# A change to a kernel

A Trainium2 kernel in raw Bass. Each change is traced through the code before it is run; then its result is given, and at the end why.

## The inputs

From the reference program:

~~~python
kernel_name = 'mk_seq_preln_d1_jaxref_r4_24ad5a'
_drawn_inputs = setup_inputs
def setup_inputs(seed: int=0):
    np.random.seed(seed)
    _w = jnp.asarray
    def _L0_attn_setup():
        import jax, jax.numpy as jnp
        import numpy as np
        import math
        DIM = 256
        NUM_HEADS = 16
        HEAD_DIM = DIM // NUM_HEADS
        MAX_BIAS = 8.0
        SCALE = HEAD_DIM ** (-0.5)
        def _alibi_slopes(n):
            def pow2(n):
                start = 2.0 ** (-2.0 ** (-(math.log2(n) - 3)))
                return [start * start ** i for i in range(n)]
            if math.log2(n).is_integer():
                return pow2(n)
            c = 2 ** math.floor(math.log2(n))
            return pow2(c) + _alibi_slopes(2 * c)[0::2][:n - c]
        def _rotate_half(t):
            t1, t2 = jnp.split(t, 2, axis=-1)
            return jnp.concatenate([-t2, t1], axis=-1)
        key = jax.random.key(seed)
        k1, k2, k3, k4 = jax.random.split(key, 4)
        B, N, C = (2, 512, DIM)
        x = jax.random.normal(k1, (B, N, C), dtype=jnp.float32)
        qkv_w = jax.random.normal(k2, (3 * C, C), dtype=jnp.float32) * C ** (-0.5)
        proj_w = jax.random.normal(k3, (C, C), dtype=jnp.float32) * C ** (-0.5)
        proj_b = jax.random.normal(k4, (C,), dtype=jnp.float32) * 0.01
        slopes = jnp.asarray(np.array(_alibi_slopes(NUM_HEADS), dtype=np.float32))
        return {'x': x, 'qkv_w': qkv_w, 'proj_w': proj_w, 'proj_b': proj_b, 'slopes': slopes}
    _L0_attn_in = _L0_attn_setup()
    def _L0_ffn_setup():
        import jax, jax.numpy as jnp
        import numpy as np
        key = jax.random.key(seed)
        k1, k2, k3, k4, k5 = jax.random.split(key, 5)
        d_in, d_out, r = (256, 256, 32)
        x = jax.random.normal(k1, (8, 2048, d_in), dtype=jnp.float32)
        W = jax.random.normal(k2, (d_out, d_in), dtype=jnp.float32) * (1.0 / np.sqrt(d_in))
        b = jax.random.normal(k3, (d_out,), dtype=jnp.float32) * 0.01
        V_r = jax.random.normal(k4, (d_in, r), dtype=jnp.float32) * (1.0 / np.sqrt(d_in))
        C = jax.random.normal(k5, (d_out, r), dtype=jnp.float32) * (1.0 / np.sqrt(r))
        return {'x': x, 'W': W, 'b': b, 'V_r': V_r, 'C': C}
    _L0_ffn_in = _L0_ffn_setup()
    _d = {'L0_attn_x': _L0_attn_in['x'], 'L0_attn_qkv_w': _L0_attn_in['qkv_w'], 'L0_attn_proj_w': _L0_attn_in['proj_w'], 'L0_attn_proj_b': _L0_attn_in['proj_b'], 'L0_attn_slopes': _L0_attn_in['slopes'], 'L0_ffn_W': _L0_ffn_in['W'], 'L0_ffn_b': _L0_ffn_in['b'], 'L0_ffn_V_r': _L0_ffn_in['V_r'], 'L0_ffn_C': _L0_ffn_in['C']}
    _x0 = _d['L0_attn_x']
    _d['L0_attn_x'] = jax.random.normal(jax.random.fold_in(jax.random.key(seed), 1), (32, 512, 256), dtype=_x0.dtype)
    del _x0
    return _d
def setup_inputs(seed=0):
    import zlib
    import numpy as np
    out = dict(_drawn_inputs(seed))
    spreads = {}
    factors = {'L0_attn_proj_b': 6.307, 'L0_ffn_b': 8.0}
    for name, (base, spread) in spreads.items():
        noise = np.random.default_rng([zlib.crc32(name.encode()), seed]).standard_normal(out[name].shape)
        drawn = base * np.exp(spread * noise) if base else spread * noise
        out[name] = jnp.asarray(drawn.astype(out[name].dtype))
    for name, factor in factors.items():
        out[name] = (out[name] * factor).astype(out[name].dtype)
    return out
~~~

## The kernel

This version passes the check below. Parts that the changes do not touch are left out, as marked.

~~~python
from contextlib import ExitStack
import numpy as np
import concourse.bass as bass
from concourse import mybir
F32 = mybir.dt.float32
F32R = mybir.dt.float32r
ALU = mybir.AluOpType
ACT = mybir.ActivationFunctionType
P = 128
NB, N, C = 32, 512, 256
H, D = 16, 16
T = N // P
KC = C // P
HG = 4
G = H // HG
NH = NB * H
R_LORA = 32
MAX_BIAS = 8.0
SCALE = float(D) ** -0.5
EPS = 1e-5
LOWEST = -3.0e38
PARTS = 3
BIAS_ROWS = 4 * (T - 1)
HALF = P // 2
STEP = PARTS + 1
BIAS_ROW = PARTS
M_ROW = BIAS_ROW + STEP * BIAS_ROWS
M_ROWS = D - BIAS_ROWS
PAIRS = 4
FREE = (T - 1) * P
U_W = FREE + H * N
FIRST_SLOT = -22
END_SLOT = (NB - 1) * H + 43
def shape_constants():
# ... lines 35 to 37 left out
    sin, cos = np.sin(freqs.astype(np.float64)).astype(f), np.cos(freqs.astype(np.float64)).astype(f)
    def rows(first, second):
        a = np.stack([first.T, second.T], 0)
        return np.broadcast_to(a[None, :, :, None, :], (2, 2, D // 2, PAIRS, N)).reshape(P, N).astype(f)
    q = np.arange(P, dtype=f)[:, None]
    before = np.minimum(np.arange(P, dtype=f)[None, :] - q, 0).astype(f)
    diag = np.minimum(q - np.arange(P, dtype=f)[None, :], 0).astype(f)
    pos = np.arange(N, dtype=f)
    qpat, kpat = np.zeros((BIAS_ROWS, N), f), np.zeros((BIAS_ROWS, N), f)
    pick = np.zeros((BIAS_ROWS, 2), f)
    r = 0
    for j in range(T - 1):
        later, mine = (pos >= (j + 1) * P).astype(f), (pos // P == j).astype(f)
        for qrow, krow in ((later * (pos - j * P), -mine), (later, mine * (pos - j * P))):
            for part in range(2):
                qpat[r], kpat[r], pick[r, part] = qrow, krow, 1
                r += 1
    assert r == BIAS_ROWS
    def spread(a):
        return np.broadcast_to(a[None, :, None, :], (2, BIAS_ROWS, PAIRS, a.shape[-1])).reshape(2 * BIAS_ROWS * PAIRS, -1)
    of_head = np.zeros((2, BIAS_ROWS, PAIRS, 2 * PAIRS), f)
    for i in range(PAIRS):
        for r in range(2):
            of_head[r, :, i, 2 * i + r] = 1
    of_head = of_head.reshape(-1, 2 * PAIRS)
    spread_den = np.zeros((G, T, HG, KC, T, 2, D, HG), f)
    for g in range(G):
        for t in range(T):
            for i in range(HG):
                spread_den[g, t, i, g // 2, t, g % 2, :, i] = 1
    spread_den = spread_den.reshape(T * H, KC * T * P)
    return {"spread_den": spread_den, "rope_cos": rows(cos, cos), "rope_sin": rows(sin, -sin), "before": before, "diag": diag,
            "qpat": qpat, "kpat": spread(kpat).astype(f), "pick": np.concatenate([spread(pick), of_head], 1).astype(f), "ident": np.eye(P, dtype=f)}
def layer(nc, x, qkv_w, proj_w, proj_b, slopes, w, wb, v_r, c_r, consts, out):
    ctx = ExitStack()
    with ctx:
        def sb(name, shape, dt=F32):
            return ctx.enter_context(nc.sbuf_tensor(name, shape, dt))
        def ps(name, shape, dt=F32):
            return ctx.enter_context(nc.psum_tensor(name, shape, dt))
        def sem(name):
            return ctx.enter_context(nc.semaphore(name))
        ident = sb("ident", [P, P])
# ... lines 81 to 83 left out
        alibi = sb("alibi", [P, U_W])
        slope8 = sb("slope8", [P, H])
# ... lines 86 to 93 left out
        spread_den = sb("spread_den", [P, KC, T, P])
        no_max = spread_den[T * H:T * H + M_ROWS, 0, :, :].rearrange("x t p -> x (t p)")
        slope_of_row = sb("slope_of_row", [P, 2])
        pick = sb("pick", [P, 2 + 2 * PAIRS])
        x_in = sb("x_in", [P, T, C])
        x2t = x_in[:, :, :].rearrange("p a b -> p (a b)").rearrange("p (k n) -> p k n", k=KC)
        stats = sb("stats", [P, 2, T, 6])
# ... lines 101 to 106 left out
        raw = sb("raw", [P, N])
        rope_a = sb("rope_a", [P, 2, N])
        rope_b = sb("rope_b", [P, 2, N])
        swapped = sb("swapped", [P, 2, N])
        halves = sb("halves", [P, 2, 2, N], F32R)
        at = sb("at", [P, 2, 2, PAIRS, 2, N], F32R)
        v_one = sb("v_one", [P, 2, T, H, D + 1])
# ... lines 114 to 116 left out
        junk = sb("junk", [P, 2, N], mybir.dt.bfloat16)
        pt = sb("pt", [P, 2, T, N])
        o_sb = sb("o_sb", [P, HG, P])
        den = sb("den", [T * H, P])
        r_den = sb("r_den", [T * H, P])
        num = sb("num", [P, KC, N])
        attn_t = sb("attn_t", [P, KC, N])
        x_res = sb("x_res", [P, T, C])
        x1 = sb("x1", [P, T, C])
        x_hat2 = sb("x_hat2", [P, T, C])
        ps_s = ps("ps_s", [P, 2, N])
        ps_t = ps("ps_t", [P, T, N])
        ps_o = ps("ps_o", [P, HG, P])
        ps_misc = ps("ps_misc", [P, 512])
        weights_loaded = sem("weights_loaded")
        tables_loaded = sem("tables_loaded")
        prepared = sem("prepared")
        weights_turned = sem("weights_turned")
        proj_ordered = sem("proj_ordered")
        act_weights = sem("act_weights")
        slope_step = sem("slope_step")
        alibi_done = sem("alibi_done")
        rows_done = sem("rows_done")
        rows_placed = sem("rows_placed")
        max_cleared = sem("max_cleared")
# ... lines 142 to 164 left out
        t_done = sem("t_done")
# ... lines 166 to 183 left out
        wld2 = pt[:, 1, :, :].rearrange("p a b -> p (a b)")
        proj_nat = wld2[:, 0:512].rearrange("p (a c) -> p a c", a=2)
        proj_turn = x_hat2[:, 0:4, :].rearrange("p a b -> p (a b)")[:, 0:512] \
            .rearrange("p (a k c) -> p a k c", a=2, k=KC)
        w_nat = wld2[:, 512:1024].rearrange("p (a c) -> p a c", a=2)
        vr_nat = wld2[:, 1024:1088].rearrange("p (a c) -> p a c", a=2)
        cr_nat = wld2[:, 1088:1152].rearrange("p (a c) -> p a c", a=2)
        before = swapped[:, 1, 0:P]
        q_rows = raw[0:BIAS_ROWS, :]
        q_placed = swapped[0:BIAS_ROWS, 0, :].bitcast(F32R)
        nk = 2 * BIAS_ROWS * PAIRS
        k_rows = x1[0:nk, 0:2, :].rearrange("p a b -> p (a b)")
        k_whole = [x1[0:nk, 2:4, :].rearrange("p a b -> p (a b)"), rope_b[0:nk, 0, :]]
        k_high = [x_hat2[0:nk, 2 * f:2 * f + 2, :].rearrange("p a b -> p (a b)") for f in range(2)]
        k_low = [num[0:nk, f, :] for f in range(2)]
        k_placed = [attn_t[0:nk, f, :].bitcast(F32R) for f in range(2)]
        minus_one = rope_b[0:M_ROWS, 1, :].bitcast(F32R)
        vc_t = x_res[0:R_LORA, 0:2, :].rearrange("p a b -> p (a b)")
        flat_t = ps_t[:, :, :].rearrange("p a n -> p (a n)")
        flat_o = ps_o[:, :, :].rearrange("p a n -> p (a n)")
        weights = [
            (ident[:, :], consts["ident"]),
            (wq_nat, qkv_w.rearrange("(a p) c -> p a c", p=P)),
            (vr_nat, v_r.rearrange("(a p) c -> p a c", p=P)),
            (cr_nat, c_r.rearrange("(a p) c -> p a c", p=P)),
            (w_nat, w.rearrange("(a p) c -> p a c", p=P)),
            (proj_nat, proj_w.rearrange("(a p) c -> p a c", p=P)),
        ]
        tables = [
            (slope8[:, :], slopes.partition_broadcast(P)), (pick[0:nk, :], consts["pick"]),
            (rope_cos[:, :], consts["rope_cos"]), (rope_sin[:, :], consts["rope_sin"]),
            (before, consts["before"]), (diag[:, :], consts["diag"]),
            (spread_den[0:T * H, :, :, :].rearrange("p a b c -> p (a b c)"), consts["spread_den"]),
            (q_rows, consts["qpat"]), (k_rows, consts["kpat"]),
            (proj_bias[:, :], proj_b.partition_broadcast(P)),
            (ffn_bias[:, :], wb.partition_broadcast(P)),
        ]
        full_at, misc_free = {}, []
        def batch_at(slot, begin):
            b, off = divmod(slot - begin, H)
            return b if off == 0 and 0 <= b < NB else None
        def group_at(slot, begin):
            gg, off = divmod(slot - begin, HG)
            return gg if off == 0 and 0 <= gg < NB * G else None
        def half_at(slot, begin):
            hb, off = divmod(slot - begin, 8)
            return hb if off == 0 and 0 <= hb < 2 * NB else None
        def head_at(slot, begin):
            return slot - begin if 0 <= slot - begin < NH else None
        def operand(n, s):
            b, h = divmod(n, H)
            f, i, r = h // 8, h % 8 // 2, h % 2
            return at[r * HALF:(r + 1) * HALF, b % 2, f, i, s, :]
        def chunk_of(cc):
            b, c = divmod(cc, 4)
            return b, c // 2, c % 2
        def tensor_program():
            pe = nc.tensor
            def misc_bank():
                if misc_free:
                    emptied, count = misc_free[-1]
                    pe.wait_ge(emptied, count)
                return ps_misc[:, :]
            def misc_filled(matmul, name, emptied, count):
                matmul.then_inc(misc_full, 1)
                misc_free.append((emptied, count))
                full_at[name] = len(misc_free)
            def turn_tokens(kind, b, kc, src, ready, ready_count, done):
                bank = misc_bank()
                pe.wait_ge(ready, ready_count)
                for t in range(T):
                    ins = pe.transpose(bank[:, t * P:(t + 1) * P], src[:, t, kc * P:(kc + 1) * P], ident[:, :])
                misc_filled(ins, (kind, b, kc), done, KC * b + kc + 1)
            def project_qk(cc, kc, bank):
                b, f, s = chunk_of(cc)
                if kc == 0 and cc % 4 == 0:
                    pe.wait_ge(xt_done, KC * (b + 1))
                col = s * C + f * P
                ins = pe.matmul(bank, wqkv_t[:, kc, col:col + P], xt[:, kc, :], start=(kc == 0), stop=(kc == KC - 1))
                if kc == KC - 1:
                    misc_filled(ins, ("qk", cc), raw_done, cc + 1)
            def linear(half, bank, kind, b, u, src, weight, ready, ready_count, done):
                if u == 0 and half == 0:
                    pe.wait_ge(ready, ready_count)
                t = 2 * u + half
                for kc in range(KC):
                    ins = pe.matmul(bank[:, half * C:(half + 1) * C], src[:, kc, t * P:(t + 1) * P], weight[:, kc, :],
                                    start=(kc == 0), stop=(kc == KC - 1))
                if half == 1:
                    misc_filled(ins, (kind, b, u), done, 2 * b + u + 1)
            def max_scores(n, t):
                k = T * n + t
                if t == 0 and n == 0:
                    pe.wait_ge(rows_placed, 16 * 24)
                if t == 0 and n % H == 0:
                    pe.wait_ge(max_cleared, 32 * (n // H + 1))
                if t == 0 and n % 8 == 0:
                    pe.wait_ge(stacked, 16 * PARTS * (n // 8 + 1))
                if k >= 2:
                    pe.wait_ge(max_done, k - 1)
                pe.matmul(ps_s[:, t % 2, :], operand(n, 0)[:, t * P:(t + 1) * P], operand(n, 1),
                          start=True, stop=True).then_inc(s_done, 1)
            def exp_scores(n, j):
                if n % HG == 0 and j == 0:
                    pe.wait_ge(max_placed, 32 * (n // HG + 1))
                if j % 2 == 0 and n:
                    pe.wait_ge(exp_done, 2 * n + j // 2 - 1)
                pe.matmul(ps_t[:, j, :], operand(n, 1)[:, j * P:(j + 1) * P], operand(n, 0),
                          start=True, stop=True).then_inc(t_done, 1)
            def weighted_values(n, j):
                gg, hh = divmod(n, HG)
# ... lines 295 to 307 left out
            def max_rows(gg):
                bank = misc_bank()
                pe.wait_ge(max_split, gg + 1)
                for t in range(T):
                    ins = pe.transpose(bank[0:2 * HG, t * P:(t + 1) * P], max2[:, t, :], ident[:, :])
                misc_filled(ins, ("max", gg), max_turned, gg + 1)
            def spread_denominators(b, kc):
                bank = misc_bank()
                if kc == 0:
                    pe.wait_ge(den_done, 2 * b + 2)
                for t in range(T):
                    ins = pe.matmul(bank[:, t * P:(t + 1) * P], spread_den[0:T * H, kc, t, :], r_den[:, :],
                                    start=True, stop=True)
                misc_filled(ins, ("den", b, kc), attn_done, KC * b + kc + 1)
            pe.wait_ge(weights_loaded, 16 * len(weights))
            pe.wait_ge(proj_ordered, 1)
            for a in range(2):
# ... lines 325 to 398 left out
        def vector_program():
            dve = nc.vector
            def slope_parts():
                steps = [0]
                def then(instruction):
                    steps[0] += 1
                    instruction.then_inc(slope_step, 1)
                    dve.wait_ge(slope_step, steps[0])
                then(dve.tensor_scalar(slope8[:, :], slope8[:, :], MAX_BIAS, None, ALU.mult))
                for f in range(2):
                    mine = slope_of_row[0:nk, f:f + 1]
                    then(dve.tensor_scalar(mine, pick[0:nk, 2:3], slope8[0:nk, 8 * f:8 * f + 1], None, ALU.mult))
                    for h in range(1, 8):
                        then(dve.scalar_tensor_tensor(out=mine, in0=pick[0:nk, 2 + h:3 + h],
                                                      scalar=slope8[0:nk, 8 * f + h:8 * f + h + 1], in1=mine,
                                                      op0=ALU.mult, op1=ALU.add))
                dve.tensor_copy(q_placed, q_rows)
                dve.memset(minus_one.bitcast(F32), -1.0)
                for f in range(2):
                    then(dve.tensor_scalar(k_whole[f], k_rows, slope_of_row[0:nk, f:f + 1], None, ALU.mult))
                    then(dve.tensor_copy(k_high[f].bitcast(F32R), k_whole[f]))
                    then(dve.tensor_tensor(k_low[f], k_whole[f], k_high[f], ALU.subtract))
                    then(dve.tensor_scalar(k_high[f], k_high[f], pick[0:nk, 0:1], None, ALU.mult))
                    dve.scalar_tensor_tensor(out=k_placed[f], in0=k_low[f], scalar=pick[0:nk, 1:2], in1=k_high[f],
                                             op0=ALU.mult, op1=ALU.add).then_inc(rows_done, 1)
            def ln_stats(b, src, ln, bn, tokens):
                for t in tokens:
                    ins = dve.bn_stats(stats[:, ln, t, :], src[:, t, :])
                if T - 1 in tokens:
                    ins.then_inc(bn, 1)
            def ln_mean_var(b, ln, bn, aggr):
                dve.wait_ge(bn, b + 1)
                dve.nop(nofuse=True)
                for t in range(T):
                    ins = dve.bn_aggr(mean_var[:, ln, t, :], stats[:, ln, t, :])
                ins.then_inc(aggr, 1)
            def row_maximum(n, t):
                gg, hh = divmod(n, HG)
                h, k = n % H, T * n + t
                if hh == 0 and t == 0 and gg >= 2:
                    dve.wait_ge(max_split, gg - 1)
                if n < H and t == 0:
                    dve.wait_ge(alibi_done, h + 1)
                dve.wait_ge(s_done, k + 1)
                dve.nop(nofuse=True)
                off = FREE + h * N - t * P
                dve.tensor_tensor_reduce(junk[:, t % 2, :], ps_s[:, t % 2, :], alibi[:, off:off + N], 1.0, LOWEST,
                                         ALU.add, ALU.max, row_max[:, gg % 2, t, hh:hh + 1]).then_inc(max_done, 1)
            def diagonal_bias(n, pair):
                h = n % H
                dve.wait_ge(t_done, T * n + 2 * pair + 2)
                whole = ps_t[:, :, :]
                blocks = bass.AP(whole.tensor, whole.offset + 2 * pair * (N + P), [[T * N, P], [N + P, 2], [1, P]])
                table = diag[:, :].rearrange("p (o q) -> p o q", o=1).broadcast_to([P, 2, P])
                dve.scalar_tensor_tensor(out=blocks, in0=table, scalar=slope8[:, h:h + 1], in1=blocks,
                                         op0=ALU.mult, op1=ALU.add).then_inc(diag_done, 1)
            def denominators(b, half):
                if half == 0:
                    dve.wait_ge(den_placed, 16 * G * (b + 1))
                    if b:
                        dve.wait_ge(misc_full, full_at["den", b - 1, KC - 1])
                mine = slice(half * HALF, (half + 1) * HALF)
                dve.reciprocal(r_den[:, mine], den[:, mine]).then_inc(den_done, 1)
            def divide(b, kc):
                dve.wait_ge(misc_full, full_at["den", b, kc])
                if kc == 0:
                    dve.wait_ge(num_placed, 16 * T * G * (b + 1))
                    if b:
                        dve.wait_ge(x1_done, 2 * b)
                dve.tensor_tensor(attn_t[:, kc, :], ps_misc[:, :], num[:, kc, :], ALU.mult).then_inc(attn_done, 1)
            def add_linear(kind, b, u, dst, other, other_ready, done):
                dve.wait_ge(misc_full, full_at[kind, b, u])
                if u == 0:
                    dve.wait_ge(other_ready, b + 1)
                bank = ps_misc[:, :]
                two = slice(2 * u, 2 * u + 2)
                dve.tensor_tensor(dst[:, two, :], bank.rearrange("p (t c) -> p t c", t=2),
                                  other[:, two, :], ALU.add).then_inc(done, 1)
            dve.memset(alibi[:, :], 0.0)
            dve.memset(v_one[:, :, :, :, :], 1.0)
            dve.memset(minus_half[:, :], -0.5)
            dve.memset(eps[:, :], EPS)
            dve.memset(ones[:, :], 1.0)
            dve.memset(no_max, 0.0)
            dve.wait_ge(x_loaded, 16)
            ln_stats(0, x_in, 0, bn_done, range(T))
            ln_mean_var(0, 0, bn_done, aggr_done)
            dve.wait_ge(weights_loaded, 16 * len(weights))
            for a in range(2):
                for kc in range(KC):
                    for g in range(2):
                        col = kc * P + g * HALF
                        src = proj_nat[:, a, col:col + HALF].rearrange("p (i d) -> p d i", i=HG)
                        dst = proj_turn[:, a, kc, g * HALF:(g + 1) * HALF].rearrange("p (d i) -> p d i", i=HG)
                        ins = dve.tensor_copy(dst, src)
            ins.then_inc(proj_ordered, 1)
# ... lines 495 to 510 left out
            for slot in range(FIRST_SLOT, END_SLOT):
                n, n7 = head_at(slot, 0), head_at(slot, 7)
                if slot == FIRST_SLOT:
                    dve.wait_ge(tables_loaded, 16 * len(tables))
                    slope_parts()
                for h in range(H):
                    if slot == h // 4 - 13:
                        dve.tensor_scalar(alibi[:, FREE + h * N:FREE + h * N + P], before, slope8[:, h:h + 1],
                                          None, ALU.mult).then_inc(alibi_done, 1)
                for half in range(2):
                    if n is not None:
# ... lines 522 to 552 left out
        def scalar_program():
            act = nc.scalar
            def copy_turned(kind, b, kc, dst, done):
                act.wait_ge(misc_full, full_at[kind, b, kc])
                act.copy(dst[:, kc, :], ps_misc[:, :]).then_inc(done, 1)
            def place_v(b, u):
                act.wait_ge(misc_full, full_at["v", b, u])
                if b >= 2:
                    act.wait_ge(pv_done, H * (b - 1))
                dst = v_one[:, b % 2, 2 * u:2 * u + 2, :, :].rearrange("p t h e -> p (t h) e")[:, :, 0:D]
                act.copy(dst, ps_misc[:, :].rearrange("p (x d) -> p x d", d=D)).then_inc(v_staged, 1)
            def place_max(gg, r):
                b, g = divmod(gg, G)
                first = 2 * (g % 2)
                row = r * HALF + M_ROW
                dst = at[row:row + STEP + 1:STEP, b % 2, g // 2, first:first + 2, 0, :]
                act.wait_ge(max_turned, gg + 1)
                act.dma_start(dst.bitcast(F32), max_t[4 * r:4 * r + 4, :].bitcast(F32)).then_inc(max_placed, 16)
            def exponentials(n, pair):
                h = n % H
                act.wait_ge(diag_done, 2 * n + pair + 1)
                if pair == 0 and n >= 2:
                    act.wait_ge(pv_done, n - 1)
                act.activation(pt[:, h % 2, 2 * pair:2 * pair + 2, :], ps_t[:, 2 * pair:2 * pair + 2, :],
                               ACT.Exp).then_inc(exp_done, 1)
            act.wait_ge(weights_turned, 1)
            act.copy(proj_t[:, 1, :], ps_s[:, 1, 0:C]).then_inc(act_weights, 1)
            for slot in range(FIRST_SLOT, END_SLOT):
                n7 = head_at(slot, 7)
                gg = group_at(slot, 12)
                if gg is not None:
                    act.wait_ge(pv_done, HG * (gg + 1))
                    if gg:
                        act.wait_ge(num_placed, 16 * T * gg)
                        act.wait_ge(den_placed, 16 * gg)
                    act.copy(o_sb[:, :, :], ps_o[:, :, :]).then_inc(o_copied, 1)
                b = batch_at(slot, -14)
                if b is not None:
# ... lines 591 to 595 left out
                if gg is not None:
                    act.wait_ge(misc_full, full_at["max", gg])
                    if gg:
                        act.wait_ge(max_placed, 32 * gg)
                    act.copy(max_t[:, :], ps_misc[0:2 * HG, :]).then_inc(max_turned, 1)
                if n7 is not None:
                    exponentials(n7, 0)
# ... lines 603 to 605 left out
                if cc is not None:
                    act.wait_ge(misc_full, full_at["qk", cc])
                    if cc:
                        act.wait_ge(rope_done, cc)
                    else:
                        act.wait_ge(rows_done, 2)
                    act.copy(raw[:, :], ps_misc[:, :]).then_inc(raw_done, 1)
                for u in range(2):
                    b = batch_at(slot, (-3, 0)[u])
# ... lines 615 to 620 left out
                if b is not None:
                    act.wait_ge(xhat_done, min(b + 4, NB))
                    copy_turned("x2t", b, 0, x2t, x2t_done)
                if n7 is not None:
# ... lines 625 to 628 left out
                if hb is not None:
                    act.wait_ge(qk_done, 2 * hb + 2)
                    if hb:
                        act.wait_ge(stacked, 16 * PARTS * hb)
                    for s in range(2):
                        act.copy(halves[:, s, 0, :], rope_a[:, s, :]).then_inc(high_done, 1)
        def pool_program():
            pool = nc.gpsimd
            def over_channels(column):
                return column.rearrange("p (t o) -> p t o", o=1).broadcast_to([P, T, C])
            def inverse_deviation(b, ln, aggr, veps, rs):
                pool.wait_ge(aggr, b + 1)
                pool.tensor_tensor(var_eps[:, ln, :], mean_var[:, ln, :, 1], eps[:, :], ALU.add).then_inc(veps, 1)
                pool.wait_ge(veps, b + 1)
                pool.tensor_tensor(rstd[:, ln, :], var_eps[:, ln, :], minus_half[:, :], ALU.pow).then_inc(rs, 1)
            def normalise(b, src, dst, ln, rs, mid, done):
                pool.wait_ge(rs, b + 1)
                pool.tensor_tensor(dst[:, :, :], src[:, :, :], over_channels(mean_var[:, ln, :, 0]),
                                   ALU.subtract).then_inc(mid, 1)
                pool.wait_ge(mid, b + 1)
                pool.tensor_tensor(dst[:, :, :], dst[:, :, :], over_channels(rstd[:, ln, :]),
                                   ALU.mult).then_inc(done, 1)
            def over_tokens(bias):
                return bias[:, :].rearrange("p (o c) -> p o c", o=1).broadcast_to([P, T, C])
            def split_max(gg):
                pool.wait_ge(max_done, HG * T * (gg + 1))
                if gg:
                    pool.wait_ge(max_turned, gg)
                one = ones[:, :].rearrange("p (a b c) -> p a b c", a=1, b=1).broadcast_to([P, T, 2, 2])
                src = row_max[:, gg % 2, :, :].rearrange("p t (i r) -> p t r i", r=2)
                dst = max2[:, :, :].rearrange("p t (r e i) -> p t r e i", r=2, e=2)
                pool.tensor_tensor(dst[:, :, :, 0, :].bitcast(F32R), src, one, ALU.mult).then_inc(max_high, 1)
                pool.wait_ge(max_high, gg + 1)
                pool.tensor_tensor(dst[:, :, :, 1, :], src, dst[:, :, :, 0, :], ALU.subtract).then_inc(max_split, 1)
            inverse_deviation(0, 0, aggr_done, veps_done, rstd_done)
            normalise(0, x_in, x_hat, 0, rstd_done, centred, xhat_done)
            pool.wait_ge(tables_loaded, 16 * len(tables))
            for slot in range(FIRST_SLOT, END_SLOT):
                gg = group_at(slot, 4)
                if gg is not None:
                    split_max(gg)
                cc = group_at(slot, -12)
                if cc is not None:
                    hb, q_or_k = divmod(cc, 2)
                    pool.wait_ge(raw_done, cc + 1)
                    if hb:
                        pool.wait_ge(swap_done, 64 * hb)
                        pool.wait_ge(low_done, 2 * hb)
                    else:
                        pool.wait_ge(rows_placed, 16 * 24)
                    pool.tensor_tensor(rope_b[:, q_or_k, :], raw[:, :], rope_sin[:, :], ALU.mult) \
                        .then_inc(turned_done, 1)
                    pool.tensor_tensor(rope_a[:, q_or_k, :], raw[:, :], rope_cos[:, :], ALU.mult) \
                        .then_inc(rope_done, 1)
                b = batch_at(slot, 33)
# ... lines 684 to 694 left out
                if hb is not None:
                    for s in range(2):
                        pool.wait_ge(high_done, 2 * hb + s + 1)
                        pool.tensor_tensor(halves[:, s, 1, :], rope_a[:, s, :], halves[:, s, 0, :].bitcast(F32),
                                           ALU.subtract).then_inc(low_done, 1)
                b = batch_at(slot, -18)
                if b:
# ... lines 702 to 720 left out
        def sync_program():
            sp = nc.sync
            def stack(hb, part, q_low, k_low):
                b, f = divmod(hb, 2)
                whole = halves[:, :, :, :]
                src = bass.AP(whole.tensor, whole.offset + q_low * N,
                              [[4 * N, P], [(2 + k_low - q_low) * N, 2], [1, N]]).bitcast(F32)
                sp.dma_start(at[part::STEP, b % 2, f, :, :, :].bitcast(F32).rearrange("x i s n -> x (i s) n"), src) \
                    .then_inc(stacked, 16)
            def clear_max(b):
                zeros = no_max.rearrange("x (o n) -> x o n", o=1).broadcast_to([M_ROWS, KC * PAIRS, N])
                for r in range(2):
                    row = r * HALF + M_ROW
                    dst = at[row:(r + 1) * HALF:STEP, b % 2, :, :, 0, :].bitcast(F32)
                    sp.dma_start(dst.rearrange("x f i n -> x (f i) n"), zeros).then_inc(max_cleared, 16)
            def place_bias_rows():
                sp.wait_ge(rows_done, 2)
                for buf in range(2):
                    for f in range(2):
                        for r in range(2):
                            row = r * HALF + BIAS_ROW
                            sp.dma_start(at[row:row + STEP * BIAS_ROWS:STEP, buf, f, :, 1, :].bitcast(F32),
                                         k_placed[f][r * (nk // 2):(r + 1) * (nk // 2), :].bitcast(F32)) \
                                .then_inc(rows_placed, 16)
                            sp.dma_start(at[row:row + STEP * BIAS_ROWS:STEP, buf, f, :, 0, :].bitcast(F32),
                                         q_placed.bitcast(F32).rearrange("x (o n) -> x o n", o=1)
                                         .broadcast_to([BIAS_ROWS, PAIRS, N])).then_inc(rows_placed, 16)
                            row = r * HALF + M_ROW
                            sp.dma_start(at[row:(r + 1) * HALF:STEP, buf, f, :, 1, :].bitcast(F32),
                                         minus_one.bitcast(F32).rearrange("x (o n) -> x o n", o=1)
                                         .broadcast_to([M_ROWS, PAIRS, N])).then_inc(rows_placed, 16)
            sp.dma_start(x_in[:, :, :], x[0].rearrange("(t p) c -> p t c", p=P)).then_inc(x_loaded, 16)
            for dst, src in weights:
                sp.dma_start(dst, src).then_inc(weights_loaded, 16)
            for slot in range(FIRST_SLOT, END_SLOT):
                b = batch_at(slot, -22)
# ... lines 757 to 761 left out
                if slot == FIRST_SLOT:
                    for dst, src in tables:
                        sp.dma_start(dst, src).then_inc(tables_loaded, 16)
                if slot == FIRST_SLOT + 1:
                    place_bias_rows()
                b = batch_at(slot, 42)
                if b is not None:
                    sp.wait_ge(y_done, 2 * (b + 1))
                    sp.dma_start(out[b].rearrange("(t p) c -> p t c", p=P), y[:, :, :]).then_inc(stored, 16)
                b = batch_at(slot, 17)
                if b is not None:
                    if b:
                        sp.wait_ge(x1_done, 2 * b)
                    sp.dma_start(x_res[:, :, :], x[b].rearrange("(t p) c -> p t c", p=P)).then_inc(res_loaded, 16)
                gg = group_at(slot, 12)
                if gg is not None:
# ... lines 778 to 781 left out
                    sp.wait_ge(o_copied, gg + 1)
                    sp.dma_start(den[g * T * HG:(g + 1) * T * HG, :], o_sb[D::32, :, :]).then_inc(den_placed, 16)
                    for t in range(T):
                        sp.dma_start(num[(g % 2) * HALF:(g % 2 + 1) * HALF, g // 2, t * P:(t + 1) * P],
                                     o_sb[32 * t:32 * t + D, :, :]).then_inc(num_placed, 16)
                hb = half_at(slot, -8)
                if hb is not None:
                    sp.wait_ge(turned_done, 2 * hb + 2)
                    if hb:
                        sp.wait_ge(qk_done, 2 * hb)
                    else:
                        sp.wait_ge(rows_placed, 16 * 24)
                        sp.wait_ge(alibi_done, H)
                    for r in range(2):
                        for e in range(2):
                            row, other = r * HALF + e * 32, r * HALF + (1 - e) * 32
                            sp.dma_start(swapped[row:row + 32, :, :], rope_b[other:other + 32, :, :]) \
                                .then_inc(swap_done, 16)
                hb = half_at(slot, -5)
                if hb is not None:
                    if hb >= 4:
                        sp.wait_ge(t_done, T * 8 * (hb - 3))
                    if hb % 2 == 0:
                        if hb >= 4:
                            sp.wait_ge(t_done, T * 8 * (hb - 2))
                        clear_max(hb // 2)
                    sp.wait_ge(high_done, 2 * hb + 2)
                    stack(hb, 0, 0, 0)
# ... lines 810 to 818 left out
_INS = ["L0_attn_x", "L0_attn_qkv_w", "L0_attn_proj_w", "L0_attn_proj_b", "L0_attn_slopes",
        "L0_ffn_W", "L0_ffn_b", "L0_ffn_V_r", "L0_ffn_C"]
def kernel(**inputs):
# ... lines 822 to 826 left out
    arrays, args, consts = {}, [], {}
    for name in _INS:
        a = _np.ascontiguousarray(inputs[name])
        arrays[f"in_{name}_dram"] = a
        args.append(nc.dram_tensor(f"in_{name}_dram", a.shape, _mybir.dt.from_np(a.dtype),
                                   kind="ExternalInput").ap())
    for name, a in shape_constants().items():
        a = _np.ascontiguousarray(a)
        arrays[f"const_{name}_dram"] = a
        consts[name] = nc.dram_tensor(f"const_{name}_dram", a.shape, _mybir.dt.from_np(a.dtype),
                                      kind="ExternalInput").ap()
    out = nc.dram_tensor("out_dram", (NB, N, C), _mybir.dt.float32, kind="ExternalOutput").ap()
# ... lines 839 to 842 left out
~~~

## The check

Each version is built for the chip and then run in the instruction-level simulator with its race detector on. The run must end, and the outputs must be finite and agree with the reference within bounds. A version can fail by a data race, a semaphore race, a deadlock, NaN or inf, wrong values, a read of memory that it has not written, or a refusal by the build. The simulator fills memory that was never written with NaN and refuses most reads of bytes that still belong to an earlier tile.

## Change 1, to the kernel above

~~~diff
--- before.py
+++ after.py
@@ -43,8 +43,8 @@
     before = np.minimum(np.arange(P, dtype=f)[None, :] - q, 0).astype(f)
     diag = np.minimum(q - np.arange(P, dtype=f)[None, :], 0).astype(f)
     pos = np.arange(N, dtype=f)
-    qpat, kpat = np.zeros((BIAS_ROWS, N), f), np.zeros((BIAS_ROWS, N), f)
-    pick = np.zeros((BIAS_ROWS, 2), f)
+    qpat, kpat = np.zeros((D, N), f), np.zeros((D, N), f)
+    pick = np.zeros((D, 2), f)
     r = 0
     for j in range(T - 1):
         later, mine = (pos >= (j + 1) * P).astype(f), (pos // P == j).astype(f)
@@ -53,13 +53,15 @@
                 qpat[r], kpat[r], pick[r, part] = qrow, krow, 1
                 r += 1
     assert r == BIAS_ROWS
+    kpat[BIAS_ROWS:], pick[BIAS_ROWS:, 0] = -1, 1
     def spread(a):
-        return np.broadcast_to(a[None, :, None, :], (2, BIAS_ROWS, PAIRS, a.shape[-1])).reshape(2 * BIAS_ROWS * PAIRS, -1)
-    of_head = np.zeros((2, BIAS_ROWS, PAIRS, 2 * PAIRS), f)
+        return np.broadcast_to(a[None, :, None, :], (2, D, PAIRS, a.shape[-1])).reshape(P, -1)
+    of_head = np.zeros((2, D, PAIRS, 2 * PAIRS + 1), f)
     for i in range(PAIRS):
         for r in range(2):
-            of_head[r, :, i, 2 * i + r] = 1
-    of_head = of_head.reshape(-1, 2 * PAIRS)
+            of_head[r, :BIAS_ROWS, i, 2 * i + r] = 1
+    of_head[:, BIAS_ROWS:, :, 2 * PAIRS] = 1
+    of_head = of_head.reshape(P, -1)
     spread_den = np.zeros((G, T, HG, KC, T, 2, D, HG), f)
     for g in range(G):
         for t in range(T):
@@ -67,7 +69,7 @@
                 spread_den[g, t, i, g // 2, t, g % 2, :, i] = 1
     spread_den = spread_den.reshape(T * H, KC * T * P)
     return {"spread_den": spread_den, "rope_cos": rows(cos, cos), "rope_sin": rows(sin, -sin), "before": before, "diag": diag,
-            "qpat": qpat, "kpat": spread(kpat).astype(f), "pick": np.concatenate([spread(pick), of_head], 1).astype(f), "ident": np.eye(P, dtype=f)}
+            "qpat": np.concatenate([qpat, qpat], 0), "kpat": spread(kpat).astype(f), "pick": np.concatenate([spread(pick), of_head], 1).astype(f), "ident": np.eye(P, dtype=f)}
 def layer(nc, x, qkv_w, proj_w, proj_b, slopes, w, wb, v_r, c_r, consts, out):
     ctx = ExitStack()
     with ctx:
@@ -94,7 +96,7 @@
         spread_den = sb("spread_den", [P, KC, T, P])
         no_max = spread_den[T * H:T * H + M_ROWS, 0, :, :].rearrange("x t p -> x (t p)")
         slope_of_row = sb("slope_of_row", [P, 2])
-        pick = sb("pick", [P, 2 + 2 * PAIRS])
+        pick = sb("pick", [P, 2 + 2 * PAIRS + 1])
         x_in = sb("x_in", [P, T, C])
         x2t = x_in[:, :, :].rearrange("p a b -> p (a b)").rearrange("p (k n) -> p k n", k=KC)
         stats = sb("stats", [P, 2, T, 6])
@@ -129,7 +131,9 @@
         ps_o = ps("ps_o", [P, HG, P])
         ps_misc = ps("ps_misc", [P, 512])
         weights_loaded = sem("weights_loaded")
+        rows_loaded = sem("rows_loaded")
         tables_loaded = sem("tables_loaded")
+        cleared = sem("cleared")
         prepared = sem("prepared")
         weights_turned = sem("weights_turned")
         proj_ordered = sem("proj_ordered")
@@ -188,16 +192,14 @@
         w_nat = wld2[:, 512:1024].rearrange("p (a c) -> p a c", a=2)
         vr_nat = wld2[:, 1024:1088].rearrange("p (a c) -> p a c", a=2)
         cr_nat = wld2[:, 1088:1152].rearrange("p (a c) -> p a c", a=2)
-        before = swapped[:, 1, 0:P]
-        q_rows = raw[0:BIAS_ROWS, :]
-        q_placed = swapped[0:BIAS_ROWS, 0, :].bitcast(F32R)
-        nk = 2 * BIAS_ROWS * PAIRS
-        k_rows = x1[0:nk, 0:2, :].rearrange("p a b -> p (a b)")
-        k_whole = [x1[0:nk, 2:4, :].rearrange("p a b -> p (a b)"), rope_b[0:nk, 0, :]]
-        k_high = [x_hat2[0:nk, 2 * f:2 * f + 2, :].rearrange("p a b -> p (a b)") for f in range(2)]
-        k_low = [num[0:nk, f, :] for f in range(2)]
-        k_placed = [attn_t[0:nk, f, :].bitcast(F32R) for f in range(2)]
-        minus_one = rope_b[0:M_ROWS, 1, :].bitcast(F32R)
+        before = wld2[:, 1152:1152 + P]
+        q_rows = o_sb[0:2 * D, :, :].rearrange("p a b -> p (a b)")
+        q_placed = x_res[0:2 * D, 2:4, :].rearrange("p a b -> p (a b)").bitcast(F32R)
+        k_rows = x1[:, 0:2, :].rearrange("p a b -> p (a b)")
+        k_whole = [x1[:, 2:4, :].rearrange("p a b -> p (a b)"), k_rows]
+        k_high = [num[:, f, :] for f in range(2)]
+        k_placed = [attn_t[:, f, :].bitcast(F32R) for f in range(2)]
+        picked = junk[:, 0, :].bitcast(F32)[:, 0:2 * PAIRS]
         vc_t = x_res[0:R_LORA, 0:2, :].rearrange("p a b -> p (a b)")
         flat_t = ps_t[:, :, :].rearrange("p a n -> p (a n)")
         flat_o = ps_o[:, :, :].rearrange("p a n -> p (a n)")
@@ -209,12 +211,14 @@
             (w_nat, w.rearrange("(a p) c -> p a c", p=P)),
             (proj_nat, proj_w.rearrange("(a p) c -> p a c", p=P)),
         ]
+        rows = [
+            (slope8[:, :], slopes.partition_broadcast(P)), (pick[:, :], consts["pick"]),
+            (k_rows, consts["kpat"]), (q_rows, consts["qpat"]),
+        ]
         tables = [
-            (slope8[:, :], slopes.partition_broadcast(P)), (pick[0:nk, :], consts["pick"]),
             (rope_cos[:, :], consts["rope_cos"]), (rope_sin[:, :], consts["rope_sin"]),
             (before, consts["before"]), (diag[:, :], consts["diag"]),
             (spread_den[0:T * H, :, :, :].rearrange("p a b c -> p (a b c)"), consts["spread_den"]),
-            (q_rows, consts["qpat"]), (k_rows, consts["kpat"]),
             (proj_bias[:, :], proj_b.partition_broadcast(P)),
             (ffn_bias[:, :], wb.partition_broadcast(P)),
         ]
@@ -274,9 +278,9 @@
             def max_scores(n, t):
                 k = T * n + t
                 if t == 0 and n == 0:
-                    pe.wait_ge(rows_placed, 16 * 24)
-                if t == 0 and n % H == 0:
-                    pe.wait_ge(max_cleared, 32 * (n // H + 1))
+                    pe.wait_ge(rows_placed, 16 * 5)
+                if t == 0 and n % H == 0 and n >= 2 * H:
+                    pe.wait_ge(max_cleared, 32 * (n // H - 1))
                 if t == 0 and n % 8 == 0:
                     pe.wait_ge(stacked, 16 * PARTS * (n // 8 + 1))
                 if k >= 2:
@@ -406,20 +410,17 @@
                     dve.wait_ge(slope_step, steps[0])
                 then(dve.tensor_scalar(slope8[:, :], slope8[:, :], MAX_BIAS, None, ALU.mult))
                 for f in range(2):
-                    mine = slope_of_row[0:nk, f:f + 1]
-                    then(dve.tensor_scalar(mine, pick[0:nk, 2:3], slope8[0:nk, 8 * f:8 * f + 1], None, ALU.mult))
-                    for h in range(1, 8):
-                        then(dve.scalar_tensor_tensor(out=mine, in0=pick[0:nk, 2 + h:3 + h],
-                                                      scalar=slope8[0:nk, 8 * f + h:8 * f + h + 1], in1=mine,
-                                                      op0=ALU.mult, op1=ALU.add))
+                    mine = slope_of_row[:, f:f + 1]
+                    then(dve.tensor_tensor_reduce(picked, pick[:, 2:2 + 2 * PAIRS], slope8[:, 8 * f:8 * f + 8], 1.0, 0.0,
+                                                  ALU.mult, ALU.add, mine))
+                    then(dve.tensor_tensor(mine, mine, pick[:, 2 + 2 * PAIRS:], ALU.add))
                 dve.tensor_copy(q_placed, q_rows)
-                dve.memset(minus_one.bitcast(F32), -1.0)
                 for f in range(2):
-                    then(dve.tensor_scalar(k_whole[f], k_rows, slope_of_row[0:nk, f:f + 1], None, ALU.mult))
+                    then(dve.tensor_scalar(k_whole[f], k_rows, slope_of_row[:, f:f + 1], None, ALU.mult))
                     then(dve.tensor_copy(k_high[f].bitcast(F32R), k_whole[f]))
-                    then(dve.tensor_tensor(k_low[f], k_whole[f], k_high[f], ALU.subtract))
-                    then(dve.tensor_scalar(k_high[f], k_high[f], pick[0:nk, 0:1], None, ALU.mult))
-                    dve.scalar_tensor_tensor(out=k_placed[f], in0=k_low[f], scalar=pick[0:nk, 1:2], in1=k_high[f],
+                    then(dve.tensor_tensor(k_whole[f], k_whole[f], k_high[f], ALU.subtract))
+                    then(dve.tensor_scalar(k_high[f], k_high[f], pick[:, 0:1], None, ALU.mult))
+                    dve.scalar_tensor_tensor(out=k_placed[f], in0=k_whole[f], scalar=pick[:, 1:2], in1=k_high[f],
                                              op0=ALU.mult, op1=ALU.add).then_inc(rows_done, 1)
             def ln_stats(b, src, ln, bn, tokens):
                 for t in tokens:
@@ -474,8 +475,6 @@
                 two = slice(2 * u, 2 * u + 2)
                 dve.tensor_tensor(dst[:, two, :], bank.rearrange("p (t c) -> p t c", t=2),
                                   other[:, two, :], ALU.add).then_inc(done, 1)
-            dve.memset(alibi[:, :], 0.0)
-            dve.memset(v_one[:, :, :, :, :], 1.0)
             dve.memset(minus_half[:, :], -0.5)
             dve.memset(eps[:, :], EPS)
             dve.memset(ones[:, :], 1.0)
@@ -483,6 +482,8 @@
             dve.wait_ge(x_loaded, 16)
             ln_stats(0, x_in, 0, bn_done, range(T))
             ln_mean_var(0, 0, bn_done, aggr_done)
+            dve.wait_ge(rows_loaded, 16 * len(rows))
+            slope_parts()
             dve.wait_ge(weights_loaded, 16 * len(weights))
             for a in range(2):
                 for kc in range(KC):
@@ -512,7 +513,7 @@
                 n, n7 = head_at(slot, 0), head_at(slot, 7)
                 if slot == FIRST_SLOT:
                     dve.wait_ge(tables_loaded, 16 * len(tables))
-                    slope_parts()
+                    dve.wait_ge(cleared, 1)
                 for h in range(H):
                     if slot == h // 4 - 13:
                         dve.tensor_scalar(alibi[:, FREE + h * N:FREE + h * N + P], before, slope8[:, h:h + 1],
@@ -607,8 +608,6 @@
                     act.wait_ge(misc_full, full_at["qk", cc])
                     if cc:
                         act.wait_ge(rope_done, cc)
-                    else:
-                        act.wait_ge(rows_done, 2)
                     act.copy(raw[:, :], ps_misc[:, :]).then_inc(raw_done, 1)
                 for u in range(2):
                     b = batch_at(slot, (-3, 0)[u])
@@ -660,8 +659,10 @@
                 pool.tensor_tensor(dst[:, :, :, 0, :].bitcast(F32R), src, one, ALU.mult).then_inc(max_high, 1)
                 pool.wait_ge(max_high, gg + 1)
                 pool.tensor_tensor(dst[:, :, :, 1, :], src, dst[:, :, :, 0, :], ALU.subtract).then_inc(max_split, 1)
+            pool.memset(v_one[:, :, :, :, :], 1.0)
             inverse_deviation(0, 0, aggr_done, veps_done, rstd_done)
             normalise(0, x_in, x_hat, 0, rstd_done, centred, xhat_done)
+            pool.memset(alibi[:, :], 0.0).then_inc(cleared, 1)
             pool.wait_ge(tables_loaded, 16 * len(tables))
             for slot in range(FIRST_SLOT, END_SLOT):
                 gg = group_at(slot, 4)
@@ -674,8 +675,6 @@
                     if hb:
                         pool.wait_ge(swap_done, 64 * hb)
                         pool.wait_ge(low_done, 2 * hb)
-                    else:
-                        pool.wait_ge(rows_placed, 16 * 24)
                     pool.tensor_tensor(rope_b[:, q_or_k, :], raw[:, :], rope_sin[:, :], ALU.mult) \
                         .then_inc(turned_done, 1)
                     pool.tensor_tensor(rope_a[:, q_or_k, :], raw[:, :], rope_cos[:, :], ALU.mult) \
@@ -733,23 +732,19 @@
                     row = r * HALF + M_ROW
                     dst = at[row:(r + 1) * HALF:STEP, b % 2, :, :, 0, :].bitcast(F32)
                     sp.dma_start(dst.rearrange("x f i n -> x (f i) n"), zeros).then_inc(max_cleared, 16)
-            def place_bias_rows():
-                sp.wait_ge(rows_done, 2)
-                for buf in range(2):
-                    for f in range(2):
-                        for r in range(2):
-                            row = r * HALF + BIAS_ROW
-                            sp.dma_start(at[row:row + STEP * BIAS_ROWS:STEP, buf, f, :, 1, :].bitcast(F32),
-                                         k_placed[f][r * (nk // 2):(r + 1) * (nk // 2), :].bitcast(F32)) \
-                                .then_inc(rows_placed, 16)
-                            sp.dma_start(at[row:row + STEP * BIAS_ROWS:STEP, buf, f, :, 0, :].bitcast(F32),
-                                         q_placed.bitcast(F32).rearrange("x (o n) -> x o n", o=1)
-                                         .broadcast_to([BIAS_ROWS, PAIRS, N])).then_inc(rows_placed, 16)
-                            row = r * HALF + M_ROW
-                            sp.dma_start(at[row:(r + 1) * HALF:STEP, buf, f, :, 1, :].bitcast(F32),
-                                         minus_one.bitcast(F32).rearrange("x (o n) -> x o n", o=1)
-                                         .broadcast_to([M_ROWS, PAIRS, N])).then_inc(rows_placed, 16)
+            def place_fourth_rows():
+                fourth = at[BIAS_ROW::STEP, :, :, :, :, :].bitcast(F32)
+                sp.wait_ge(rows_done, 1)
+                sp.dma_start(fourth[:, :, :, :, 0, :].rearrange("x b f i n -> x (b f i) n"),
+                             q_placed.bitcast(F32).rearrange("x (o n) -> x o n", o=1)
+                             .broadcast_to([2 * D, 2 * KC * PAIRS, N])).then_inc(rows_placed, 16)
+                for f in range(2):
+                    sp.wait_ge(rows_done, f + 1)
+                    for buf in range(2):
+                        sp.dma_start(fourth[:, buf, f, :, 1, :], k_placed[f].bitcast(F32)).then_inc(rows_placed, 16)
             sp.dma_start(x_in[:, :, :], x[0].rearrange("(t p) c -> p t c", p=P)).then_inc(x_loaded, 16)
+            for dst, src in rows:
+                sp.dma_start(dst, src).then_inc(rows_loaded, 16)
             for dst, src in weights:
                 sp.dma_start(dst, src).then_inc(weights_loaded, 16)
             for slot in range(FIRST_SLOT, END_SLOT):
@@ -763,7 +758,7 @@
                     for dst, src in tables:
                         sp.dma_start(dst, src).then_inc(tables_loaded, 16)
                 if slot == FIRST_SLOT + 1:
-                    place_bias_rows()
+                    place_fourth_rows()
                 b = batch_at(slot, 42)
                 if b is not None:
                     sp.wait_ge(y_done, 2 * (b + 1))
@@ -789,9 +784,6 @@
                     sp.wait_ge(turned_done, 2 * hb + 2)
                     if hb:
                         sp.wait_ge(qk_done, 2 * hb)
-                    else:
-                        sp.wait_ge(rows_placed, 16 * 24)
-                        sp.wait_ge(alibi_done, H)
                     for r in range(2):
                         for e in range(2):
                             row, other = r * HALF + e * 32, r * HALF + (1 - e) * 32
@@ -801,9 +793,8 @@
                 if hb is not None:
                     if hb >= 4:
                         sp.wait_ge(t_done, T * 8 * (hb - 3))
-                    if hb % 2 == 0:
-                        if hb >= 4:
-                            sp.wait_ge(t_done, T * 8 * (hb - 2))
+                    if hb % 2 == 0 and hb >= 4:
+                        sp.wait_ge(t_done, T * 8 * (hb - 2))
                         clear_max(hb // 2)
                     sp.wait_ge(high_done, 2 * hb + 2)
                     stack(hb, 0, 0, 0)
~~~

### Trace

1. Hunks in order.
 - `shape_constants`: `qpat`, `kpat`, `pick` grow from 12 to 16 rows. `kpat` rows 12 to 15 become -1 and `pick` column 0 there 1. `of_head` gains a ninth column. `qpat` is doubled to 32 rows.
 - `pick` tile: 11 columns. New semaphores: `rows_loaded`, `cleared`.
 - Aliases: `before` to `pt[:, 1]`; `q_rows` to `o_sb`; `q_placed` to `x_res[0:32, 2:4]`; `k_high` to `num`; `k_whole[1]` to `k_rows`; `picked` to `junk`. `k_low` and `minus_one` go.
 - Four DMAs move from `tables` to `rows`, leaving 8 tables.
 - PE waits: `rows_placed` 80, `max_cleared` only from n = 32.
 - `slope_parts` rewritten and run before the weight wait. The two large memsets go to Pool.
 - First-trip waits go from ACT (`rows_done`), Pool (`rows_placed`) and SP (`rows_placed`, `alibi_done`).
 - `place_fourth_rows`: 5 DMAs instead of 24. `clear_max` is skipped for b = 0 and 1.

2. Constant shapes. `spread(kpat)` is (2, 16, 4, 512) reshaped to (128, 512), matching `k_rows`. `pick` is 2 + 9 = 11 columns by 128, matching `sb("pick", [P, 2 + 2 * PAIRS + 1])`. `qpat` is (32, 512), matching `o_sb[0:2 * D]` flattened from 4 × 128. The shapes agree.

3. Do the fourth rows land on the right partitions? `at[BIAS_ROW::STEP]` names 3, 7, ..., 127, which is 32 partitions. Position x = 16r + j is partition 64r + 3 + 4j. The source row for (r, j, i) is 64r + 4j + i, which in flat order fills destination (x, i). For r = 0, j = 12, the partition is 51 = `M_ROW`; for r = 1, j = 15, it is 127. The q source x = 16r + j reads `qpat` row j, with zeros in rows 12 to 15. Partition steps stay in dim 0, as the Trainium skill requires on its DMA page. Merging `(b f i)` has strides 8192, 4096, and 1024 elements, with counts 2, 2, 4, so it is a single stride.

4. Do the values match? For j < 12, `pick[:, 2:10]` has a single 1 at 2i + r, and the reduction against `slope8[:, 8f:8f+8]` gives that head's slope; the ninth column adds 0. For j ≥ 12 the reduction gives 0 and the column adds 1, so `k_whole` is -1. Its high part is -1, low 0, and `pick` columns (1, 0) leave -1. That equals the old `minus_one`. The argument order of `tensor_tensor_reduce` (1.0, initial, op0, op1, accumulator) matches `row_maximum`; an initial 0.0 suits ADD.

5. In-place aliases. For f = 0, `k_whole[0]` is x1 columns 512 to 1023, so `k_rows` survives. For f = 1, `tensor_scalar(k_rows, k_rows, ...)` overwrites the table after its last other reader. The subtraction into `k_whole[f]` follows the `k_high` copy, and every step goes through `then`, which waits on `slope_step`. The final op reads two finished operands. Input and output coincide exactly, so no shifted overlap appears.

6. Is `picked` legal? `junk[:, 0, :]` is 512 bf16, 1024 bytes, read as 256 fp32; eight columns are used at an aligned start. Later writes to `junk` are on DVE too, after many semaphore waits. Whether the builder accepts a widening bitcast is not shown by another line; nothing printed speaks against it.

7. Is `q_placed` complete when SP reads it? It is copied on DVE without an increment, and SP waits `rows_done` ≥ 1. That increment is on a later DVE instruction in a strict FIFO, separated by several `slope_step` waits. Next, `k_placed[1]` is guarded by `sp.wait_ge(rows_done, f + 1)` = 2. Both orders hold.

8. Reuse of the scratch.
 - `o_sb` is first written by ACT at slot 12 after `pv_done` 4.
 - Those products need `max_scores`, hence `rows_placed` 80, hence the DMAs and DVE reads.
 - `num` is written by SP at slot 12 after `o_copied`.
 - `x_res` is reloaded at slot 17 with no wait for b = 0, but SP has passed `o_copied` 1 at slot 12, which follows the read of `q_placed`.
 - `attn_t` is written by `divide` after `num_placed`. `x1` is written by DVE later still.
 - `vc_t` uses `x_res` columns `0:2`, apart from `2:4`.
 
 Each old reader is behind a chain.

9. `slope_parts` now precedes weight preparation. The printed preparation scratch is `proj_turn` in `x_hat2`, and `k_high` has left `x_hat2`. Lines 325 to 398 and 495 to 510 are partly hidden; whether they use `num` or `attn_t` cannot be seen, and no guess is made.

10. `before` occupies `wld2[:, 1152:1280]`. `cr_nat` ends at 1152 and the half holds 2048 columns. DVE reads it at slots -13 to -10 after `tables_loaded` 128. ACT writes `pt[:, 1]` for head 1 at slot 8, after `diag_done` 3 from the same DVE queue. Closed.

11. Removed first-trip waits. ACT's `rows_done` guarded `q_rows` in `raw`. Pool's `rows_placed` guarded `k_whole[1]` and `minus_one` in `rope_b`. SP's pair guarded `q_placed` and `before` in `swapped`. None of these buffers holds an alias any longer. Does another access lean on them? The PE wait of 80 still stands before any score, so the fourth rows are covered.

12. `clear_max` counts. Buffers 0 and 1 get zero q rows 12 to 15 from the broadcast, before n = 0. For n = 32 PE waits 32 × 1, met by the b = 2 clear at hb = 4. For n = 496 it waits 32 × 30, and clears run b = 2 to 31, thirty of them. The hb = 4 clear waits `t_done` 4 × 8 × 2 = 64, heads 0 to 15 done with buffer 0. The b = 3 clear waits 128, which includes exp scores of head 31. Could its partial increments satisfy the b = 2 wait of 32? By schedule PE's scores for n = 32 (slot 32) precede exp scores of n = 31 (slot 38), so the third clear cannot start before that wait passed. `no_max` is still zeroed on DVE.

13. `place_max` writes partitions 51 and 55 of r = 0. For b = 0 or 1 it follows `max_turned`, which derives from scores behind `rows_placed` 80. Ordered after the zero fill.

14. Pool memsets. `v_one` is filled before `inverse_deviation`. ACT's `place_v` waits on a PE result that needs `x_hat`, signalled by `xhat_done` from Pool. The skill notes that consecutive Pool instructions are no barrier between cores, yet each core does its share in order, and `xhat_done` needs all eight, so the earlier memset is finished. `alibi` carries `.then_inc(cleared, 1)` and DVE waits `cleared` 1 at `FIRST_SLOT`, before slot -13. Both are SBUF.

15. Deadlock check. SP issues `x_in`, `rows`, `weights`, tables; DVE waits `rows_loaded` 64 from four DMAs. Pool's `cleared` needs only `aggr_done`, incremented earlier on DVE. SP waits `rows_done` at slot -21, incremented before DVE's slot loop. There is no cycle. `rows_placed` totals 16 × 5 = 80, as PE asks.

16. Weighing. No printed fault remains. The riskiest new access is `q_placed` in `x_res`, read by a DMA and reloaded at slot 17 without its own wait; `sp.wait_ge(o_copied, gg + 1)` at slot 12 closes it. Remaining doubt lies in hidden preparation lines and the widening bitcast. The forecast is that this version will pass.

Verdict before the run: it passes the check (chance of passing: 85 in 100).

### Result

The version passed the check. It also gave the right result on a Trainium2 chip.

## Why change 1 passed

A near version failed with a data race:

~~~text
RaceCondition: Single-core race (core 0)
WRITE(at) without proper synchronization with prior op WRITE(at) that updates rows_placed to 16, but this WRITE only waited on rows_placed >= 0. Both are SDMA packets (numbered per (queue, engine) ring, over the whole run, in the order their producers registered them): prior is packets on HWDGE queue of SP (qSPDynamicHW) engines 0,1,2,3,4,5,6,7,8,9,10,11,12,13,14,15 (#18 on engine 0); current is packets on HWDGE queue of SP (qSPDynamicHW) engines 0,1,2,3 (#28 on engine 0): the two DMAs spray these bytes over their engines differently (or the simulator does not know which engine moves which byt [cut]
[cut]
~~~

From that version to this one:

~~~diff
--- before.py
+++ after.py
@@ -280,6 +280,6 @@
                 if t == 0 and n == 0:
                     pe.wait_ge(rows_placed, 16 * 5)
-                if t == 0 and n % H == 0:
-                    pe.wait_ge(max_cleared, 32 * (n // H + 1))
+                if t == 0 and n % H == 0 and n >= 2 * H:
+                    pe.wait_ge(max_cleared, 32 * (n // H - 1))
                 if t == 0 and n % 8 == 0:
                     pe.wait_ge(stacked, 16 * PARTS * (n // 8 + 1))
@@ -794,7 +794,6 @@
                     if hb >= 4:
                         sp.wait_ge(t_done, T * 8 * (hb - 3))
-                    if hb % 2 == 0:
-                        if hb >= 4:
-                            sp.wait_ge(t_done, T * 8 * (hb - 2))
+                    if hb % 2 == 0 and hb >= 4:
+                        sp.wait_ge(t_done, T * 8 * (hb - 2))
                         clear_max(hb // 2)
                     sp.wait_ge(high_done, 2 * hb + 2)
~~~

The easiest break is in `at`, on the fourth rows 12 to 15 of the q side. The broadcast in `place_fourth_rows` now covers all 16 rows per half, including the four from `M_ROW` that `clear_max` also writes. Before the change the bias DMAs stopped at `BIAS_ROWS` on that side, so the two were disjoint, and SP also waited `rows_placed` 16 * 24 before its first swap.

The near version still ran `clear_max(0)` and `clear_max(1)` with no wait on `rows_placed`. Its message gives a prior write that brings `rows_placed` to 16, the first DMA of the new function, and a current write on engines 0 to 3. That is a clear, whose outer dim is `M_ROWS` = 4: the other printed SP writes to `at`, in `stack` and `place_fourth_rows`, have an outer dim of 32. Both DMAs share the SP queue; the Trainium skill says that a queue does not order two DMAs and that the completion semaphore does. This rule decides the case.

Here `if hb % 2 == 0 and hb >= 4:` drops those two clears, since `qpat` rows 12 to 15 already bring zeros. The first clear, for batch 2, waits `t_done` 64, which lies behind PE's `rows_placed` wait of 80. The PE wait `32 * (n // H - 1)` matches the fewer clears.

The trace in hindsight. The forecast was right. Step 12 decided it, with step 13 for `place_max`, though it never asked whether broadcast and clear overlap unordered, and step 16 named `q_placed` as the riskiest access instead.

False: step 1, "leaving 8 tables": 11 less 4 is 7. Step 10, "`tables_loaded` 128": 16 * 7 is 112. Step 5, "every step goes through `then`": the final `scalar_tensor_tensor` only increments `rows_done`. Step 12, "the third clear": the clear of batch 3 is the second. None changes the verdict.

Step 12's PE slot order rests on left-out lines; step 9 declined to guess. The pass settles the doubts about preparation scratch and the widening bitcast of `junk`, for the build and simulator; the chip run also gave the right result.

To carry over. When one DMA is widened to cover rows that another DMA also writes, check that the second is ordered, directly or through a chain, after the first's completion, even on one queue; if the second is dropped, recount every wait on its semaphore.
